# A change to a kernel

A Trainium2 kernel in Tile. Each change is traced through the code before it is run; then its result is given, and at the end why.

## The inputs

From the reference program:

~~~python
kernel_name = 'mk_conv_preact_d2_conv_nhwc768_6fa7ff'
def setup_inputs(seed: int = 0):
    np.random.seed(seed)
    _w = jnp.asarray
    def _rec_inputs():
        import jax
        import jax.numpy as jnp
        _gk = jax.random.key(seed)
        x = -0.0005963 + 1.001 * jax.random.normal(jax.random.fold_in(_gk, 1), (4, 32, 32, 768), jnp.float32)
        return x
    x = _rec_inputs()
    def _L0_conv_setup():
        import jax, jax.numpy as jnp
        import numpy as np
        NUM_HEADS = 12
        def _get_rel_pos(size: int, rel_pos: jnp.ndarray) -> jnp.ndarray:
            coords = jnp.arange(size)[:, None] - jnp.arange(size)[None, :] + (size - 1)
            return rel_pos[coords]
        key = jax.random.key(seed)
        ks = jax.random.split(key, 6)
        C = 768
        hd = C // NUM_HEADS
        H = W = 32
        x = jax.random.normal(ks[0], (4, H, W, C), dtype=jnp.float32)
        Wqkv = jax.random.normal(ks[1], (C, 3 * C), dtype=jnp.float32) * 0.02
        Wproj = jax.random.normal(ks[2], (C, C), dtype=jnp.float32) * 0.02
        bproj = jax.random.normal(ks[3], (C,), dtype=jnp.float32) * 0.02
        rel_pos_h = jax.random.normal(ks[4], (2 * H - 1, hd), dtype=jnp.float32) * 0.02
        rel_pos_w = jax.random.normal(ks[5], (2 * W - 1, hd), dtype=jnp.float32) * 0.02
        return {'x': x, 'Wqkv': Wqkv, 'Wproj': Wproj, 'bproj': bproj, 'rel_pos_h': rel_pos_h, 'rel_pos_w': rel_pos_w}
    _L0_conv_all = _L0_conv_setup()
    _L0_conv_in = {k: v for k, v in _L0_conv_all.items() if k in ('Wqkv', 'Wproj', 'bproj', 'rel_pos_h', 'rel_pos_w', )}
    del _L0_conv_all
    def _L1_conv_setup():
        import jax, jax.numpy as jnp
        import numpy as np
        NUM_HEADS = 12
        def _rel_index(size):
            return jnp.arange(size)[:, None] - jnp.arange(size)[None, :] + (size - 1)
        key = jax.random.key(seed)
        ks = jax.random.split(key, 7)
        B, H, W, C = (192, 14, 14, 768)
        d = C // NUM_HEADS
        L = 2 * 14 - 1
        return {'x': jax.random.normal(ks[0], (B, H, W, C), dtype=jnp.float32), 'qkv_w': jax.random.normal(ks[1], (3 * C, C), dtype=jnp.float32) * 0.02, 'qkv_b': jax.random.normal(ks[2], (3 * C,), dtype=jnp.float32) * 0.02, 'proj_w': jax.random.normal(ks[3], (C, C), dtype=jnp.float32) * 0.02, 'proj_b': jax.random.normal(ks[4], (C,), dtype=jnp.float32) * 0.02, 'rel_pos_h': jax.random.normal(ks[5], (L, d), dtype=jnp.float32) * 0.02, 'rel_pos_w': jax.random.normal(ks[6], (L, d), dtype=jnp.float32) * 0.02}
    _L1_conv_all = _L1_conv_setup()
    _L1_conv_in = {k: v for k, v in _L1_conv_all.items() if k in ('qkv_w', 'qkv_b', 'proj_w', 'proj_b', 'rel_pos_h', 'rel_pos_w', )}
    del _L1_conv_all
    return {
        "x": x,
        "L0_conv_Wqkv": _L0_conv_in["Wqkv"],
        "L0_conv_Wproj": _L0_conv_in["Wproj"],
        "L0_conv_bproj": _L0_conv_in["bproj"],
        "L0_conv_rel_pos_h": _L0_conv_in["rel_pos_h"],
        "L0_conv_rel_pos_w": _L0_conv_in["rel_pos_w"],
        "L1_conv_qkv_w": _L1_conv_in["qkv_w"],
        "L1_conv_qkv_b": _L1_conv_in["qkv_b"],
        "L1_conv_proj_w": _L1_conv_in["proj_w"],
        "L1_conv_proj_b": _L1_conv_in["proj_b"],
        "L1_conv_rel_pos_h": _L1_conv_in["rel_pos_h"],
        "L1_conv_rel_pos_w": _L1_conv_in["rel_pos_w"],
    }
~~~

## The kernel

This version passes the check below.

~~~python
from contextlib import ExitStack
import concourse.bass as bass
import concourse.tile as tile
from concourse import mybir
from concourse._compat import with_exitstack
from concourse.masks import make_identity
FP = mybir.dt.float32
AF = mybir.ActivationFunctionType
ALU = mybir.AluOpType
ENGINES = {getattr(mybir.EngineType, e) for e in ("PE", "DVE", "Activation", "Pool", "SP")}
P = 128
B, HW, C = 4, 32, 768
S = HW * HW
NH, D = 12, 64
NC = C // P
NT = S // P
NG, GS = 32, C // 32
EPS = 1e-5
SCALE = D ** -0.5
HALF = 512
LAYERS = 2
NP = NH // 2
FULL = 2 * HW - 1
BIG = 3.0e38
AHEAD = 3
@with_exitstack
def attention_blocks(ctx: ExitStack, tc: tile.TileContext, a: dict, out: bass.AP):
    nc = tc.nc
    PSUM = bass.MemoryType.PSUM
    const = ctx.enter_context(tc.tile_pool(name="const", bufs=1))
    wpool = ctx.enter_context(tc.tile_pool(name="weights", bufs=3))
    wopool = ctx.enter_context(tc.tile_pool(name="wo", bufs=3))
    xpool = ctx.enter_context(tc.tile_pool(name="x", bufs=NC + AHEAD))
    apool = ctx.enter_context(tc.tile_pool(name="attn", bufs=6))
    qkpool = ctx.enter_context(tc.tile_pool(name="qk", bufs=2))
    vpool = ctx.enter_context(tc.tile_pool(name="v", bufs=2))
    scpool = ctx.enter_context(tc.tile_pool(name="sc", bufs=6))
    tmppool = ctx.enter_context(tc.tile_pool(name="tmp", bufs=2))
    tbpool = ctx.enter_context(tc.tile_pool(name="tb", bufs=3))
    ptpool = ctx.enter_context(tc.tile_pool(name="pt", bufs=2))
    relpool = ctx.enter_context(tc.tile_pool(name="rel", bufs=2))
    xspool = ctx.enter_context(tc.tile_pool(name="xs", bufs=1))
    iopool = ctx.enter_context(tc.tile_pool(name="io", bufs=4))
    small = ctx.enter_context(tc.tile_pool(name="small", bufs=4))
    dram = ctx.enter_context(tc.tile_pool(name="scratch", bufs=1, space=bass.MemoryType.DRAM))
    dram2 = ctx.enter_context(tc.tile_pool(name="scratch2", bufs=2, space=bass.MemoryType.DRAM))
    ps_s = ctx.enter_context(tc.tile_pool(name="ps_s", bufs=2, space=PSUM))
    ps_m = ctx.enter_context(tc.tile_pool(name="ps_m", bufs=2, space=PSUM))
    mid = [dram.tile([C, S], FP, tag=f"mid{b}", name=f"mid{b}") for b in range(B)]
    srcs = [[a["x"][b] for b in range(B)], mid]
    dsts = [mid, [out[b] for b in range(B)]]
    images = [(l, b) for l in range(LAYERS) for b in range(B)]
    NI = len(images)
    NPAIR = NI * NP
    xn_of, w_of, wo_of = {im: [] for im in range(NI)}, {}, {}
    def load_x(im, c):
        l, b = images[im]
        x = xpool.tile([P, S], FP, tag="xn", name=f"xn_{im}_{c}")
        xn_of[im].append(x)
        nc.sync.dma_start(out=x, in_=srcs[l][b][c * P : (c + 1) * P, :])
    def load_w(g, which):
        im, pair = divmod(g, NP)
        src = a[f"wqkv{images[im][0]}"][pair].rearrange("k p (c o) -> k p c o", c=NC)
        w = wpool.tile([P, NC, P], FP, tag="w", name=f"w_{g}_{which}")
        w_of[g, which] = w
        nc.sync.dma_start(out=w, in_=src[which])
    for c in range(NC):
        load_x(0, c)
    for which in range(3):
        load_w(0, which)
    ident = const.tile([P, P], FP, tag="ident", name="ident")
    make_identity(nc, ident)
    tabs = []
    for l in range(LAYERS):
        tab = const.tile([P, 2, 2 * HW], FP, tag=f"tab{l}", name=f"tab{l}")
        nc.gpsimd.memset(tab, 0.0)
        for i, ax in enumerate("hw"):
            src = a[f"rel{ax}{l}"]
            n = src.shape[1]
            nc.sync.dma_start(out=tab[:, i, FULL - n : FULL], in_=src)
            if n < FULL:
                nc.gpsimd.tensor_copy(
                    tab[:, i, : FULL - n],
                    tab[:, i, FULL - n : FULL - n + 1].to_broadcast([P, FULL - n]),
                )
        nc.gpsimd.tensor_scalar(tab, tab, 1.0 / SCALE, None, ALU.mult)
        tabs.append(tab.rearrange("p a r -> p (a r)"))
    bo = []
    for l in range(LAYERS):
        t = const.tile([P, NC], FP, tag=f"bo{l}", name=f"bo{l}")
        nc.sync.dma_start(out=t, in_=a[f"bo{l}"])
        bo.append(t)
    bqkv = const.tile([P, 3, NP], FP, tag="bqkv", name="bqkv")
    nc.sync.dma_start(out=bqkv, in_=a["bqkv1"].rearrange("p (k n) -> p k n", k=3))
    mv_of = {
        im: const.tile([P, NC, 2], FP, tag=f"mv{im}", name=f"mv_{im}") for im in range(NI)
    }
    half_stats = {}
    def stats(im, c, i, x):
        if i == 0:
            half_stats[im] = small.tile([P, 2, 6], FP, tag="st", name=f"st_{im}_{c}")
        st = half_stats[im]
        nc.vector.bn_stats(st[:, i, :], x)
        if i == 1:
            nc.vector.bn_aggr(mv_of[im][:, c, :], st.rearrange("p i s -> p (i s)"))
    def load_stats(im, c, i):
        l, b = images[im]
        if c < AHEAD:
            x = xn_of[im][c][:, i * HALF : (i + 1) * HALF]
            later.append(lambda: stats(im, c, i, x))
            return
        x = xspool.tile([P, HALF], FP, tag="xs", name=f"xs_{im}_{c}_{i}")
        nc.sync.dma_start(out=x, in_=srcs[l][b][c * P : (c + 1) * P, i * HALF : (i + 1) * HALF])
        later.append(lambda: stats(im, c, i, x))
    def norm(im):
        per = dram2.tile([C, 2], FP, tag="per", name=f"per_{im}")
        back = dram2.tile([C, 2], FP, tag="back", name=f"back_{im}")
        g = small.tile([NG, 2, GS, 2], FP, tag="g", bufs=1, name=f"g_{im}")
        st = small.tile([NG, 2, 6], FP, tag="gst", bufs=1, name=f"gst_{im}")
        mv = small.tile([NG, 3, 2], FP, tag="gmv", bufs=1, name=f"gmv_{im}")
        nrm = small.tile([P, NC, 2], FP, tag="nrm", bufs=2, name=f"nrm_{im}")
        def gather():
            nc.sync.dma_start(out=per.rearrange("(c p) s -> p c s", p=P), in_=mv_of[im])
        def by_group():
            nc.sync.dma_start(out=g[:, 0, :, :], in_=per.rearrange("(g k) s -> g k s", k=GS))
        def groups():
            for k in range(2):
                nc.vector.bn_stats(st[:, k, :], g[:, 0, :, k])
                nc.vector.bn_aggr(mv[:, k, :], st[:, k, :])
            nc.vector.tensor_scalar(mv[:, 2, 0:1], mv[:, 0, 1:2], mv[:, 1, 0:1], EPS, ALU.add, ALU.add)
            nc.scalar.activation(mv[:, 2, 1:2], mv[:, 2, 0:1], AF.Sqrt)
            nc.vector.reciprocal(mv[:, 2, 0:1], mv[:, 2, 1:2])
            for k, x in enumerate((mv[:, 0, 0:1], mv[:, 2, 0:1])):
                nc.vector.tensor_copy(g[:, 1, :, k], x.to_broadcast([NG, GS]))
            nc.sync.dma_start(out=back.rearrange("(g k) s -> g k s", k=GS), in_=g[:, 1, :, :])
        def spread():
            nc.sync.dma_start(out=nrm, in_=back.rearrange("(c p) s -> p c s", p=P))
        def apply(c):
            nc.vector.tensor_scalar(
                xn_of[im][c], xn_of[im][c], nrm[:, c, 0:1], nrm[:, c, 1:2], ALU.subtract, ALU.mult
            )
        return [gather, by_group, groups, spread], apply
    qkv_of, v_of, rel_of, t_of = {}, {}, {}, {}
    def project_in(g, which, i):
        im, pair = divmod(g, NP)
        l = images[im][0]
        xn, w = xn_of[im], w_of[g, which]
        cols = slice(i * HALF, (i + 1) * HALF)
        if i == 0:
            pool, tag = (tmppool, "tmp") if which == 2 else (qkpool, "qk"[which])
            qkv_of[g, which] = pool.tile([P, S], FP, tag=tag, name=f"{'qkv'[which]}_{g}")
        to = qkv_of[g, which][:, cols]
        if which == 2:
            to = qkv_of[g, 2].rearrange("p (k j y) -> p y k j", y=4, k=NT)[:, 2 * i : 2 * i + 2]
        t = ps_m.tile([P, 2, HALF], FP, tag="m", name=f"pj_{g}_{which}_{i}")
        for c in range(NC):
            for a in range(2):
                rows = slice(a * D, (a + 1) * D)
                nc.tensor.matmul(
                    t[:, a, :], lhsT=w[rows, c, :], rhs=xn[c][rows, cols],
                    start=(c == 0), stop=(c == NC - 1),
                )
            if c < NC - 1:
                yield True
        t = [t[:, a, :] for a in range(2)]
        if which == 2:
            t = [x.rearrange("p (y k j) -> p y k j", y=2, k=NT) for x in t]
        if l == 0:
            nc.scalar.copy(to, t[0])
        else:
            nc.scalar.activation(to, t[0], AF.Identity, bias=bqkv[:, which, pair : pair + 1])
        nc.vector.tensor_tensor(to, t[1], to, ALU.add)
        if which == 0:
            (later if g else mid).append(lambda: positions(g, i))
        if which == 2 and i == 1:
            late.append(lambda: turn_values(g))
        if i == 1 and g + 1 < NPAIR:
            later.append(lambda: load_w(g + 1, which))
        if which == 2 and i == 1 and pair == NP - 1 and im + 1 < NI:
            for c in range(AHEAD, NC):
                load_x(im + 1, c)
        yield True
    def turn_values(g):
        v_of[g] = vpool.tile([P, NT, P], FP, tag="v", name=f"v_{g}")
        t = ps_m.tile([P, NT, P], FP, tag="m", name=f"vt_{g}")
        for k in range(NT):
            nc.tensor.transpose(t[:, k, :], qkv_of[g, 2][:, k * P : (k + 1) * P], ident)
        nc.scalar.copy(v_of[g], t)
    def positions(g, i):
        l = images[g // NP][0]
        q = qkv_of[g, 0]
        if i == 0:
            t_of[g] = dram2.tile([S, 2 * P], FP, tag="tdr", name=f"tdr_{g}")
            rel_of[g] = relpool.tile([P, 2, 2, NT, HW], FP, tag="rel", name=f"rel_{g}")
        ps = ps_m.tile([P, 2, 4, P], FP, tag="m", name=f"tp_{g}_{i}")
        for j in range(4):
            for h in range(2):
                rows = slice(h * D, (h + 1) * D)
                at = 4 * i + j
                nc.tensor.matmul(
                    ps[:, h, j, :], lhsT=q[rows, at * P : (at + 1) * P], rhs=tabs[l][rows, :],
                    start=True, stop=True,
                )
        t = tmppool.tile([P, 4, 2, P], FP, tag="tmp", name=f"t_{g}_{i}")
        nc.scalar.copy(t, ps.rearrange("p h j r -> p j h r"))
        td = t_of[g]
        nc.scalar.dma_start(
            out=td[i * HALF : (i + 1) * HALF, :].rearrange("(j p) r -> p j r", p=P),
            in_=t.rearrange("p j h r -> p j (h r)"),
        )
        if i == 1:
            later.append(lambda: diagonals(g))
    def diagonals(g):
        td = t_of[g]
        for h in range(2):
            for ax in range(2):
                for y in range(4):
                    at = HW * y * 2 * P + h * P + HW - 1 + 2 * HW * ax - (y if ax == 0 else 0)
                    src = bass.AP(
                        td.tensor, td.offset + at,
                        [[2 * P - ax, HW], [P * 2 * P - (4 if ax == 0 else 0), NT], [1, HW]],
                    )
                    nc.sync.dma_start(out=rel_of[g][32 * y : 32 * y + 32, h, ax, :, :], in_=src)
    sc_of, st_of, tb_of, pt_of, attn_of = {}, {}, {}, {}, {}
    def biases(g, n):
        rel = rel_of[g]
        for h in range(2):
            sc = scpool.tile([P, HW, HW], FP, tag="sc", name=f"sc_{g}_{n}_{h}")
            sc_of[g, n, h] = sc
            nc.gpsimd.tensor_tensor(
                sc, rel[:, h, 0, n, :].unsqueeze(2).to_broadcast([P, HW, HW]),
                rel[:, h, 1, n, :].unsqueeze(1).to_broadcast([P, HW, HW]), ALU.add,
            )
    def scores(g, n):
        q, k = qkv_of[g, 0], qkv_of[g, 1]
        ps = [ps_s.tile([P, S], FP, tag="s", name=f"s_{g}_{n}_{h}") for h in range(2)]
        for i in range(2):
            cols = slice(i * HALF, (i + 1) * HALF)
            for h in range(2):
                rows = slice(h * D, (h + 1) * D)
                nc.tensor.matmul(
                    ps[h][:, cols], lhsT=q[rows, n * P : (n + 1) * P], rhs=k[rows, cols],
                    start=True, stop=True,
                )
        scale = SCALE if g // NP < B else SCALE * SCALE
        st = small.tile([P, 3, 2], FP, tag="sm", name=f"sm_{g}_{n}")
        st_of[g, n] = st
        for h in range(2):
            sc = sc_of[g, n, h].rearrange("p y x -> p (y x)")
            nc.vector.tensor_tensor_reduce(
                out=sc, in0=ps[h], in1=sc, scale=-scale, scalar=BIG, op0=ALU.add, op1=ALU.min,
                accum_out=st[:, 0, h : h + 1],
            )
            nc.scalar.activation(
                sc, sc, AF.Exp, bias=st[:, 0, h : h + 1], scale=-1.0,
                accum_out=st[:, 1, h : h + 1],
            )
    def divide(g, n):
        st = st_of[g, n]
        nc.vector.reciprocal(st[:, 2, :], st[:, 1, :])
        for h in range(2):
            sc = sc_of[g, n, h].rearrange("p y x -> p (y x)")
            nc.gpsimd.tensor_scalar(sc, sc, st[:, 2, h : h + 1], 1.0, ALU.mult, ALU.mult)
    def turn(g, n):
        quarter, j = divmod(n, 2)
        for h in range(2):
            if j == 0:
                tb_of[h] = tbpool.tile([P, HW, 2, HW], FP, tag="tb", name=f"tb_{g}_{n}_{h}")
            tb = tb_of[h]
            nc.vector.transpose(tb[:, :, j, :], sc_of[g, n, h])
            if j == 1:
                td = dram2.tile([P, S * 2], FP, tag=f"td{h}", name=f"td_{g}_{n}_{h}")
                nc.sync.dma_start(out=td, in_=tb.rearrange("p k n i -> p (k n i)"))
                behind.append(lambda queue=None, h=h, td=td: read_back(g, quarter, h, td, queue))
    def read_back(g, quarter, h, td, queue=None):
        pt = ptpool.tile([P, 4, NT, 2 * HW], FP, tag=f"pt{h}", name=f"pt_{g}_{quarter}_{h}")
        pt_of[g, quarter, h] = pt
        (queue or nc.sync).dma_start(
            out=pt.rearrange("p r k t -> p r (k t)"),
            in_=td.rearrange("(r j) (y t) -> (j y) r t", r=4, y=4),
        )
    def weigh(g, quarter):
        if quarter == 0:
            attn_of[g] = apool.tile([P, S], FP, tag="attn", name=f"attn_{g}")
        av = ps_m.tile([P, S], FP, tag="m", name=f"av_{g}_{quarter}")[:, : 2 * P]
        for k in range(NT):
            for h in range(2):
                rows = slice(h * D, (h + 1) * D)
                nc.tensor.matmul(
                    av[rows, :], lhsT=v_of[g][:, k, rows], rhs=pt_of[g, quarter, h][:, :, k, :],
                    start=(k == 0), stop=(k == NT - 1),
                )
        at = quarter * 2 * P
        nc.vector.tensor_copy(
            attn_of[g][:, at : at + 2 * P].rearrange("p (n r i) -> p r n i", n=2, r=4),
            av.rearrange("p (r n i) -> p r n i", n=2, r=4),
        )
    def cuts(im):
        return [0, NC // 2, NC] if im + 1 < NI else [0, NC // 2, NC - 1, NC]
    parts = [(im, p, o, i) for im in range(NI) for p in range(2) for o in range(NC) for i in range(2)]
    place = {part: at for at, part in enumerate(parts)}
    part_of, res_of, sum_of = {}, {}, {}
    fetched = [0, 0]
    def fetch(upto):
        while fetched[0] <= min(upto + 2, len(parts) - 1):
            im, p, o, i = parts[fetched[0]]
            c0, c1 = cuts(im)[p : p + 2]
            if i == 0:
                w = wopool.tile([P, NC // 2, P], FP, tag="wo", name=f"wo_{im}_{p}_{o}")
                nc.sync.dma_start(
                    out=w[:, : c1 - c0, :],
                    in_=a[f"wo{images[im][0]}"][o][:, c0 * P : c1 * P].rearrange(
                        "p (c o) -> p c o", o=P
                    ),
                )
                for c in range(c0, c1):
                    wo_of[im, o, c] = w[:, c - c0, :]
            fetched[0] += 1
        while fetched[1] <= min(upto, len(parts) - 1):
            im, p, o, i = parts[fetched[1]]
            l, b = images[im]
            if (p, o, i) == (0, 0, 0):
                part_of[im] = dram2.tile([C, S], FP, tag="part", name=f"part_{im}")
            res = iopool.tile([P, HALF], FP, tag="res", name=f"res_{im}_{p}_{o}_{i}")
            res_of[im, p, o, i] = res
            src = srcs[l][b] if p == 0 else part_of[im]
            nc.sync.dma_start(out=res, in_=src[o * P : (o + 1) * P, i * HALF : (i + 1) * HALF])
            fetched[1] += 1
    def fetch_last():
        im = NI - 1
        w = wpool.tile([P, NC, P], FP, tag="w", name="w_last")
        src = a[f"wo{images[im][0]}"].rearrange("o p (c k) -> c p o k", c=NC)
        nc.sync.dma_start(out=w, in_=src[NC - 1])
        for o in range(NC):
            wo_of[im, o, NC - 1] = w[:, o, :]
            sum_of[o] = xpool.tile([P, S], FP, tag="xn", name=f"sum_{o}")
    def project_out(im, p, o, i):
        l, b = images[im]
        rows = slice(o * P, (o + 1) * P)
        cols = slice(i * HALF, (i + 1) * HALF)
        c0, c1 = cuts(im)[p : p + 2]
        t = ps_m.tile([P, S], FP, tag="m", name=f"o_{im}_{p}_{o}_{i}")[:, :HALF]
        for c in range(c0, c1):
            nc.tensor.matmul(
                t, lhsT=wo_of[im, o, c], rhs=attn_of[im * NP + c][:, cols],
                start=(c == c0), stop=(c == c1 - 1),
            )
            if c < c1 - 1:
                yield True
        at_end = im + 1 == NI and p > 0
        res = sum_of[o][:, cols] if at_end else res_of[im, p, o, i]
        if p == 0:
            nc.vector.scalar_tensor_tensor(res, t, bo[l][:, o : o + 1], res, ALU.add, ALU.add)
        else:
            add = res_of[im, p, o, i] if p == 1 else res
            nc.vector.tensor_tensor(res, t, add, ALU.add)
        if p == 1 and l + 1 < LAYERS:
            stats(im + B, o, i, res)
        dst = part_of[im] if p == 0 else dsts[l][b]
        if at_end:
            if p == 2:
                nc.sync.dma_start(out=dst[rows, cols], in_=res)
        else:
            early.append(lambda: nc.sync.dma_start(out=dst[rows, cols], in_=res))
        if i == 1 and p < 2:
            early.append(lambda: fetch(place[im, p, o, i] + 4))
        yield True
    early, mid, later, late, behind = [], [], [], [], []
    def run(todo):
        while todo:
            todo.pop(0)()
    def prepare(g):
        return [(project_in(g, which, i), NC) for which in range(3) for i in range(2)]
    def put_out(im, p, groups):
        c0, c1 = cuts(im)[p : p + 2]
        return [(project_out(im, p, at // 2, at % 2), c1 - c0) for at in groups]
    def at_outputs(groups):
        return groups[0][1] if groups and groups[0][1] <= NC // 2 else 0
    def take(groups, n):
        while groups and n > 0:
            group, count = groups[0]
            if next(group, None) is None:
                groups.pop(0)
            else:
                groups[0] = (group, count - 1)
                n -= 1
        while groups and groups[0][1] == 0:
            for _ in groups.pop(0)[0]:
                pass
    with tc.manual_schedule(engines=ENGINES):
        for c in range(NC):
            for i in range(2):
                stats(0, c, i, xn_of[0][c][:, i * HALF : (i + 1) * HALF])
        stages, apply = norm(0)
        for stage in stages:
            stage()
        for c in range(NC):
            apply(c)
        todo = prepare(0)
        take(todo, 2 * NC)
        mid.pop(0)()
        take(todo, NC)
        mid.pop(0)()
        later.pop()()
        take(todo, 2 * NC)
        run(later)
        fetch(3)
        biases(0, 0)
        scores(0, 0)
        divide(0, 0)
        biases(0, 1)
        units = [(g, n) for g in range(NPAIR) for n in range(NT)]
        for at, (g, n) in enumerate(units):
            im, pair = divmod(g, NP)
            end = im + 1 == NI
            if n == 0:
                shares = [NC] * NT
                ins = (todo if at == 0 else []) + (prepare(g + 1) if g + 1 < NPAIR else [])
                if pair < 3:
                    if im == 0:
                        shares = [NC] * 6 + [0, NC] if pair == 0 else [NC] * 4 + [0, NC, 0, NC]
                    todo = ins + (put_out(im - 1, 1, range(4 * pair, 4 * pair + 4)) if im else [])
                elif pair < NP - 1:
                    todo = ins + put_out(im, 0, range(4 * pair - 12, 4 * pair - 8))
                    if pair == 3 and not end:
                        stages, apply = norm(im + 1)
                else:
                    todo = ins + put_out(im, 0, range(8, 12))
                    if end:
                        fetch_last()
                        todo += put_out(im, 1, range(12)) + put_out(im, 2, range(0, 12, 2))
                        shares = [6, 3, 3, 4, 2, 4, 2, 6]
            if pair < 3 and not end and n % 4 == 0 and 2 * pair + n // 4 < AHEAD:
                load_x(im + 1, 2 * pair + n // 4)
            if pair < 3 and im + 1 < B and n % 2 == 0:
                c, i = divmod(4 * pair + n // 2, 2)
                load_stats(im + 1, (c + AHEAD) % NC, i)
            run(early)
            early, later = later, early
            if at + 2 < len(units):
                biases(*units[at + 2])
            if at + 1 < len(units):
                scores(*units[at + 1])
            ready = late[:1]
            del late[:1]
            ready_reads = list(behind)
            behind.clear()
            if pair == 3 and n % 2 and not end:
                stages[n // 2]()
            if pair == 4 and n in range(2, 2 + AHEAD) and not end:
                apply(n - 2)
            if pair == NP - 1 and n == 0 and not end:
                for c in range(AHEAD, NC):
                    apply(c)
            share = shares[n]
            first = min(share, at_outputs(todo)) if n % 2 == 0 else 0
            take(todo, first)
            turn(g, n)
            run(ready_reads)
            if at + 1 < len(units):
                divide(*units[at + 1])
            take(todo, share - first)
            if n % 2 == 0 and at > 3:
                weigh(units[at - 4][0], units[at - 4][1] // 2)
            run(ready)
        for read in behind:
            read(nc.scalar)
        weigh(NPAIR - 1, 2)
        while todo:
            take(todo, 1)
            run(early)
        weigh(NPAIR - 1, 3)
        todo = put_out(NI - 1, 2, range(1, 12, 2))
        take(todo, len(todo))
def kernel(
    x, L0_conv_Wqkv, L0_conv_Wproj, L0_conv_bproj, L0_conv_rel_pos_h, L0_conv_rel_pos_w,
    L1_conv_qkv_w, L1_conv_qkv_b, L1_conv_proj_w, L1_conv_proj_b, L1_conv_rel_pos_h,
    L1_conv_rel_pos_w,
):
    import concourse.bacc as bacc
    import numpy as np
    from concourse.bass_utils import run_bass_kernel_spmd
    def by_pair(w):
        return w.reshape(NC, P, 3, NP, P).transpose(3, 2, 1, 0, 4).reshape(NP, 3, P, NC * P)
    def by_output(w):
        return w.reshape(NC, P, NC, P).transpose(2, 1, 0, 3).reshape(NC, P, NC * P)
    def table(r):
        r = np.asarray(r)[::-1].T
        return np.concatenate([r, r], axis=0)
    arrays = {
        "x": np.asarray(x).reshape(B, S, C).transpose(0, 2, 1),
        "wqkv0": by_pair(np.asarray(L0_conv_Wqkv)),
        "wqkv1": by_pair(np.asarray(L1_conv_qkv_w).T),
        "wo0": by_output(np.asarray(L0_conv_Wproj)),
        "wo1": by_output(np.asarray(L1_conv_proj_w).T),
        "bqkv1": np.asarray(L1_conv_qkv_b).reshape(3 * NP, P).T,
        "bo0": np.asarray(L0_conv_bproj).reshape(NC, P).T,
        "bo1": np.asarray(L1_conv_proj_b).reshape(NC, P).T,
        "relh0": table(L0_conv_rel_pos_h),
        "relw0": table(L0_conv_rel_pos_w),
        "relh1": table(L1_conv_rel_pos_h),
        "relw1": table(L1_conv_rel_pos_w),
    }
    arrays = {n: np.ascontiguousarray(v) for n, v in arrays.items()}
    nc = bacc.Bacc("TRN2", target_bir_lowering=False, num_devices=1)
    aps = {n: nc.dram_tensor(f"in_{n}", v.shape, FP, kind="ExternalInput").ap() for n, v in arrays.items()}
    out = nc.dram_tensor("out", (B, C, S), FP, kind="ExternalOutput").ap()
    with tile.TileContext(nc) as tc:
        attention_blocks(tc, aps, out)
    r = run_bass_kernel_spmd(nc, [{f"in_{n}": v for n, v in arrays.items()}], core_ids=[0])
    got = r.results[0]["out"]
    return np.ascontiguousarray(got.transpose(0, 2, 1)).reshape(B, HW, HW, C)
~~~

## The check

Each version is built for the chip and then run in the instruction-level simulator with its race detector on. The run must end, and the outputs must be finite and agree with the reference within bounds. A version can fail by a data race, a semaphore race, a deadlock, NaN or inf, wrong values, a read of memory that it has not written, or a refusal by the build. The simulator fills memory that was never written with NaN and refuses most reads of bytes that still belong to an earlier tile. Tile gives a tile its slot at its first write; tiles of one tag take their slots in the order in which the code first writes them, while other ready work may be reordered; a deadlock over slots is found when the kernel is built. The race detector takes semaphore waits and drains, with what follows from them, as order. Queue order serves between TensorE's matmuls and transposes, except in the row-tile case below; on another engine it does not order a compute instruction's write after an earlier compute instruction's read, whatever the distance. It also counts as data races, when nothing orders them, two engines on one PSUM bank and 32-partition quadrant, reads included; two matmuls from different row tiles of one tiling mode into one bank and quadrant; and two Pool instructions in which different Q7 cores both read or both write the same 16 partitions, the cores being counted from each operand's start partition. A wait on an engine's compute instruction covers its earlier compute instructions. Most reads of SBUF or PSUM bytes last written under another tensor's name are refused, padding included.

## Change 1, to the kernel above

~~~diff
--- before.py
+++ after.py
@@ -271,7 +271,9 @@
             if j == 1:
                 td = dram2.tile([P, S * 2], FP, tag=f"td{h}", name=f"td_{g}_{n}_{h}")
                 nc.sync.dma_start(out=td, in_=tb.rearrange("p k n i -> p (k n i)"))
-                behind.append(lambda queue=None, h=h, td=td: read_back(g, quarter, h, td, queue))
+                (behind if quarter % 2 else behind2).append(
+                    lambda queue=None, h=h, td=td: read_back(g, quarter, h, td, queue)
+                )
     def read_back(g, quarter, h, td, queue=None):
         pt = ptpool.tile([P, 4, NT, 2 * HW], FP, tag=f"pt{h}", name=f"pt_{g}_{quarter}_{h}")
         pt_of[g, quarter, h] = pt
@@ -279,21 +281,23 @@
             out=pt.rearrange("p r k t -> p r (k t)"),
             in_=td.rearrange("(r j) (y t) -> (j y) r t", r=4, y=4),
         )
-    def weigh(g, quarter):
-        if quarter == 0:
+    def weigh(g, quarters):
+        if quarters[0] == 0:
             attn_of[g] = apool.tile([P, S], FP, tag="attn", name=f"attn_{g}")
-        av = ps_m.tile([P, S], FP, tag="m", name=f"av_{g}_{quarter}")[:, : 2 * P]
-        for k in range(NT):
-            for h in range(2):
-                rows = slice(h * D, (h + 1) * D)
-                nc.tensor.matmul(
-                    av[rows, :], lhsT=v_of[g][:, k, rows], rhs=pt_of[g, quarter, h][:, :, k, :],
-                    start=(k == 0), stop=(k == NT - 1),
-                )
-        at = quarter * 2 * P
+        n = len(quarters)
+        av = ps_m.tile([P, S], FP, tag="m", name=f"av_{g}_{quarters[0]}")[:, : n * 2 * P]
+        for at, quarter in enumerate(quarters):
+            for k in range(NT):
+                for h in range(2):
+                    rows = slice(h * D, (h + 1) * D)
+                    nc.tensor.matmul(
+                        av[rows, at * 2 * P : (at + 1) * 2 * P], lhsT=v_of[g][:, k, rows],
+                        rhs=pt_of[g, quarter, h][:, :, k, :], start=(k == 0), stop=(k == NT - 1),
+                    )
+        at = quarters[0] * 2 * P
         nc.vector.tensor_copy(
-            attn_of[g][:, at : at + 2 * P].rearrange("p (n r i) -> p r n i", n=2, r=4),
-            av.rearrange("p (r n i) -> p r n i", n=2, r=4),
+            attn_of[g][:, at : at + n * 2 * P].rearrange("p (q n r i) -> p q r n i", q=n, n=2, r=4),
+            av.rearrange("p (q r n i) -> p q r n i", q=n, n=2, r=4),
         )
     def cuts(im):
         return [0, NC // 2, NC] if im + 1 < NI else [0, NC // 2, NC - 1, NC]
@@ -363,9 +367,9 @@
         else:
             early.append(lambda: nc.sync.dma_start(out=dst[rows, cols], in_=res))
         if i == 1 and p < 2:
-            early.append(lambda: fetch(place[im, p, o, i] + 4))
+            (early if im + 1 == NI else later).append(lambda: fetch(place[im, p, o, i] + 4))
         yield True
-    early, mid, later, late, behind = [], [], [], [], []
+    early, mid, later, late, behind, behind2 = [], [], [], [], [], []
     def run(todo):
         while todo:
             todo.pop(0)()
@@ -374,8 +378,6 @@
     def put_out(im, p, groups):
         c0, c1 = cuts(im)[p : p + 2]
         return [(project_out(im, p, at // 2, at % 2), c1 - c0) for at in groups]
-    def at_outputs(groups):
-        return groups[0][1] if groups and groups[0][1] <= NC // 2 else 0
     def take(groups, n):
         while groups and n > 0:
             group, count = groups[0]
@@ -414,11 +416,11 @@
             im, pair = divmod(g, NP)
             end = im + 1 == NI
             if n == 0:
-                shares = [NC] * NT
+                shares = [6, 6, 0, 6, 12, 6, 0, 12]
                 ins = (todo if at == 0 else []) + (prepare(g + 1) if g + 1 < NPAIR else [])
                 if pair < 3:
-                    if im == 0:
-                        shares = [NC] * 6 + [0, NC] if pair == 0 else [NC] * 4 + [0, NC, 0, NC]
+                    if at == 0:
+                        shares = [12, 6, 0, 6, 12, 6, 0, 0]
                     todo = ins + (put_out(im - 1, 1, range(4 * pair, 4 * pair + 4)) if im else [])
                 elif pair < NP - 1:
                     todo = ins + put_out(im, 0, range(4 * pair - 12, 4 * pair - 8))
@@ -429,11 +431,11 @@
                     if end:
                         fetch_last()
                         todo += put_out(im, 1, range(12)) + put_out(im, 2, range(0, 12, 2))
-                        shares = [6, 3, 3, 4, 2, 4, 2, 6]
+                        shares = [0, 6, 6, 4, 2, 2, 0, 8]
             if pair < 3 and not end and n % 4 == 0 and 2 * pair + n // 4 < AHEAD:
                 load_x(im + 1, 2 * pair + n // 4)
-            if pair < 3 and im + 1 < B and n % 2 == 0:
-                c, i = divmod(4 * pair + n // 2, 2)
+            if pair < 3 and im + 1 < B and n in (1, 3, 5, 6):
+                c, i = divmod(4 * pair + n // 2 + (n == 6), 2)
                 load_stats(im + 1, (c + AHEAD) % NC, i)
             run(early)
             early, later = later, early
@@ -441,35 +443,39 @@
                 biases(*units[at + 2])
             if at + 1 < len(units):
                 scores(*units[at + 1])
-            ready = late[:1]
-            del late[:1]
-            ready_reads = list(behind)
-            behind.clear()
-            if pair == 3 and n % 2 and not end:
-                stages[n // 2]()
-            if pair == 4 and n in range(2, 2 + AHEAD) and not end:
-                apply(n - 2)
-            if pair == NP - 1 and n == 0 and not end:
-                for c in range(AHEAD, NC):
-                    apply(c)
-            share = shares[n]
-            first = min(share, at_outputs(todo)) if n % 2 == 0 else 0
-            take(todo, first)
+            if late and n == NT - 1 or at == 1:
+                late.pop(0)()
+            run(behind)
+            behind, behind2 = behind2, behind
+            if pair == 3 and n in (1, 3, 6, 7) and not end:
+                stages[(1, 3, 6, 7).index(n)]()
+            if pair == 4 and n in (2, 6) and not end:
+                apply(n // 4)
             turn(g, n)
-            run(ready_reads)
             if at + 1 < len(units):
                 divide(*units[at + 1])
-            take(todo, share - first)
-            if n % 2 == 0 and at > 3:
-                weigh(units[at - 4][0], units[at - 4][1] // 2)
-            run(ready)
-        for read in behind:
+            share = shares[n]
+            if pair == 4 and n == 7 and not end:
+                take(todo, 3)
+                share -= 3
+                for c in range(2, NC):
+                    apply(c)
+            take(todo, share)
+            if n == 6:
+                weigh(g, (0, 1))
+            elif n == 2 and g:
+                weigh(g - 1, (2, 3))
+        run(behind)
+        run(early)
+        run(later)
+        for read in behind2:
             read(nc.scalar)
-        weigh(NPAIR - 1, 2)
+        weigh(NPAIR - 1, (2,))
         while todo:
             take(todo, 1)
             run(early)
-        weigh(NPAIR - 1, 3)
+            run(later)
+        weigh(NPAIR - 1, (3,))
         todo = put_out(NI - 1, 2, range(1, 12, 2))
         take(todo, len(todo))
 def kernel(
~~~

### Trace

1. The hunks in order.
 - `turn`: read-backs go to `behind` (odd quarter) or the new `behind2` (even quarter).
 - `weigh`: takes a tuple of quarters; up to 512 columns of one `ps_m` tile; the copy to `attn` has four free dims.
 - `project_out`: `fetch` goes to `later` except in the last image.
 - `at_outputs` is removed; `behind2` is created.
 - `shares`: new lists.
 - `load_stats`: called at `n in (1, 3, 5, 6)` with index `4 * pair + n // 2 + (n == 6)`.
 - Loop body: `turn_values` at n = 7 or at = 1; stages at 1, 3, 6, 7; `apply` at pair 4; `weigh` at n = 6 and n = 2.
 - Tail: drains of `behind`, `early`, `later`, `behind2`.

2. Read-backs. `run(behind)`, then the swap, then `turn`.
 - n=1 puts quarter 0 on `behind2`; n=2 swaps it into `behind`; n=3 runs it, and `turn` puts quarter 1 on `behind`; n=4 runs that.
 - Quarter 2 (n=5) runs at n=7, quarter 3 (n=7) at the next n=0.
 - `pt` has 2 slots per head. Quarter 2's `pt` at n=7 needs quarter 0 released, and `weigh(g, (0, 1))` was issued at n=6. The next quarter 0 read at n=3 follows `weigh(g - 1, (2, 3))` at n=2.
 - `td{h}`: quarter 2's write at n=5 comes after quarter 0's read at n=3.
 - After the last unit `run(behind)` issues quarter 3; `behind2` is empty. The program order holds.

3. `weigh`. Does the second quarter's `start` damage the first? Both lie in columns 0:512 of one bank (2 KiB). The Trainium skill's PSUM page says the first matmul of a group clears bits over bank × quadrant, not data. Quarter 0's eight k steps are all issued before quarter 1 starts, so its sums stay. The heads differ in column tile (rows 0:64 and 64:128), with K=128 for both. The copy's destination has strides 256, 32, 128, 1, so four free dims; the SBUF page describes a 4-D operand layout, so this fits.

4. Shares. `prepare(g+1)` is 36 steps, four out groups are 12, total 48; `[6, 6, 0, 6, 12, 6, 0, 12]` sums to 48. For at = 0, 6 remaining steps plus 36 is 42, and `[12, 6, 0, 6, 12, 6, 0, 0]` sums to 42.
 - q ends at n=1, k at n=4, v at n=5, outputs at n=7.
 - `scores(g+1, 0)` at n=7 follows k. `positions` run at n=2 and n=3, `diagonals` at n=4, `biases(g+1, 0)` at n=6.
 - The `tmp` tag order is t0 (n=2), t1 (n=3), v (n=4); t1 needs the old v, which `turn_values` read at the previous n=7.
 - At at = 1 `late` holds v of g=0, projected at at = 0, so the pop succeeds.

5. Stages and `apply`. `spread` is at pair 3 n=7, `apply(0)` at pair 4 n=2, `apply(1)` at n=6, and 2 to 5 at n=7. `load_x` for c = 3..5 is issued with v's last step at pair 4 n=5. The next image's projections start at pair 5 n=0, after all six.

6. `fetch`. Outputs at n=7 queue `early` stores (next n=0) and `later` fetches (next n=1). `res` has 4 slots, the four stores are issued before the refills, and the next use is at n=7. In the last image the stores precede `fetch` in `early`. Last-image outputs: p=0 uses 12 steps by n=2; p=1 begins at n=3 after `weigh(46, (2, 3))` at n=2.

7. `load_stats` indices. The old line used n = 0, 2, 4, 6, giving 0, 1, 2, 3 per pair. The new line gives:
 - n=1: 1 // 2 = 0; n=3: 1; n=5: 2;
 - n=6: 6 // 2 = 3, plus `(n == 6)` = 1, so 4.

 So pair 0 gives 0, 1, 2, 4; pair 1 gives 4, 5, 6, 8; pair 2 gives 8, 9, 10, 12. Indices 3, 7 and 11 are never called, and 4 and 8 are called twice.

8. What these mean for image 1, with `(c + AHEAD) % NC`:
 - 0, 1: chunk 3, both halves, so `bn_aggr` writes `mv[:, 3, :]`.
 - 2: chunk 4, half 0 only; index 3 was its half 1.
 - 4 (twice), 5: chunk 5, aggregated.
 - 6: chunk 0, half 0 only; index 7 was its half 1.
 - 8 (twice), 9: chunk 1, aggregated.
 - 10: chunk 2, half 0 only; index 11 was its half 1.
 - 12: divmod gives c=6, i=0, so chunk 9 % 6 = 3, half 0 again, without aggregation.

 In `stats`, `bn_aggr` runs only under `if i == 1`. Hence `mv_of[1][:, c, :]` is written for c = 1, 3, 5 and never for 0, 2, 4.

9. Does another line write those columns before they are read? The prelude loop calls `stats(0, ...)` only. `project_out` calls `stats(im + B, ...)`, which begins at image 4. Nothing memsets `mv_of`; each is its own `const` tile with one slot. So no writer exists for image 1.

10. The reader is `gather`, at image 0, pair 3, n=1: `nc.sync.dma_start(out=per.rearrange(...), in_=mv_of[im])` with im=1. It takes all `[P, NC, 2]`, the 6 unwritten words per partition (3 chunks × 2) included. The simulator's fill there is NaN; if carried on, it goes through `per` and `g` into `bn_stats`, then the group scale and `xn` of image 1. This is certain on every schedule, as no order of instructions supplies a missing write.

11. Weighing. Slots, PSUM banks, read-backs and shares close. The one fault found is the index at n=6, and the first event is the `gather` DMA reading never-written `mv` columns. The literal class is a read of unwritten memory; the nearest rival is the same event reported as NaN on the way. The forecast is failure by reading memory that was never written.

Verdict before the run: it reads memory that it has not written, or goes out of bounds (chance of passing: 3 in 100).

### Result

The version read memory that it had not written, or went out of bounds.

~~~text
RuntimeError: Attempt to read data for sbuf tensor mv_1_156 (id: 22) accessed memory that's partially uninitialized
~~~

## Trying a fix

Steps 7 to 10 found it: mv_1_156 is mv_of[1], partially written because chunks 0, 2 and 4 never reach bn_aggr. The term `(n == 6)` that the change added skips indices 3, 7 and 11; without it, n // 2 at 1, 3, 5, 6 gives 0, 1, 2, 3.

~~~diff
--- before.py
+++ after.py
@@ -436,5 +436,5 @@
                 load_x(im + 1, 2 * pair + n // 4)
             if pair < 3 and im + 1 < B and n in (1, 3, 5, 6):
-                c, i = divmod(4 * pair + n // 2 + (n == 6), 2)
+                c, i = divmod(4 * pair + n // 2, 2)
                 load_stats(im + 1, (c + AHEAD) % NC, i)
             run(early)
~~~

Pairs 0 to 2 now cover indices 0 to 11 once each, so every chunk of images 1 to 3 has both halves and its bn_aggr before gather at pair 3. At pair 0 n=6 the single xs slot is asked for before the n=5 statistics are issued, but the failing version had that same order and was built, and the statistics need nothing from the new load. Later phases never reached in that run remain the main risk. Chance of passing: 88 in 100.

The patched version passed the check.

The run confirms that dropping `(n == 6)` removes the partial read of `mv_1_156` and that the rest of change 1 passes in the simulator; the patched version was not run on a chip. The patch cures the fault: the missing `bn_aggr` writes now occur. It adds no order and takes back nothing of the change but the term `(n == 6)`; the new trips `n in (1, 3, 5, 6)` stay. No hunk was tested alone.

## Why change 1 failed

The deciding rule is that most reads of memory never written are refused, here the `gather` DMA's; it comes from the check and the message. In `stats` the write stands under `if i == 1`, so each chunk needs its odd index. Before the change, n = 0, 2, 4, 6 with the same `n // 2` supplied all of them. A chip would be harmed too (not run): group statistics would be formed from whatever those `mv` bytes held.

The trace in hindsight. The forecast of a read of unwritten memory was right, for the real cause. Step 7 decided it by evaluating `n // 2` at 5 and 6, and steps 8 to 10 carried the gap to the reader; these four hold. Recounted: 6 unwritten words per partition; shares sum to 48 and 42. The first run settles that the partial read is refused as such, before any NaN is reported. The patched version differs from the failing one only in this line, and its pass agrees, in the simulator, with the closures on read-backs, `weigh`, shares and `fetch`; they are untested on a chip.

To carry over. When a change moves a call to other loop trips and adjusts its index formula, evaluate the formula at each new trip and check that every index whose write a later read needs still occurs before that read.
